# A change to a kernel

A Trainium2 kernel in Tile. Each change is traced through the code before it is run; then its result is given, and at the end why.

## The inputs

From the reference program:

~~~python
kernel_name = 'mk_flamingo_gated_d2_seqx_r2_d0c4ad'
~~~

The reference program's inputs, by name, type and shape:

~~~text
x: float32 [4, 1024, 1024]
ctx_2048: float32 [4, 1024, 1024]
g_xattn: float32 [2]
g_ffn: float32 [2]
L0_ffn_weight: float32 [1024, 1024]
L0_ffn_norm_weight: float32 [1024]
L1_ffn_router_w: float32 [1024, 8]
L1_ffn_Wa: float32 [8, 1024, 128]
L1_ffn_Wb: float32 [8, 128, 1024]
~~~

## The kernel

This version passes the check below. Parts that the changes do not touch are left out, as marked.

~~~python
import math
from contextlib import ExitStack
import concourse.bass as bass
import concourse.tile as tile
from concourse import bass_isa, mybir
from concourse.ap import dram_disjoint_views
from concourse.masks import make_identity, make_upper_triangular
from concourse._compat import with_exitstack
F32 = mybir.dt.float32
BF16 = mybir.dt.bfloat16
I32 = mybir.dt.int32
U32 = mybir.dt.uint32
# ... lines 13 to 16 left out
PSUM = bass.MemoryType.PSUM
DRAM = bass.MemoryType.DRAM
P = 128
D = 1024
NB = D // P
HALF = 512
NE = 8
TOP_K = 2
NC = 2 * NE
ORDERED = {
    mybir.EngineType.PE, mybir.EngineType.DVE, mybir.EngineType.Activation, mybir.EngineType.Pool,
}
W_COL, K_COL, B_COL, XW = D, D + 2, D + 3, D + 4
# ... lines 30 to 38 left out
MAGIC = 1.5 * 2.0**23
# ... lines 40 to 42 left out
def flamingo_kernel(
# ... lines 44 to 48 left out
    g_xattn: bass.AP,
    g_ffn: bass.AP,
    w_t: bass.AP,
    gamma: bass.AP,
    w_router: bass.AP,
    wa: bass.AP,
    wb: bass.AP,
    out: bass.AP,
):
    nc = tc.nc
    B, S, _ = x.shape
    NT = B * S // P
    TPB = S // P
# ... lines 62 to 64 left out
    const = ctx.enter_context(tc.tile_pool(name="const", bufs=1))
    small = ctx.enter_context(tc.tile_pool(name="small", bufs=4))
    dram = ctx.enter_context(tc.tile_pool(name="dram", bufs=1, space=DRAM))
    ident = const.tile([P, P], F32, name="ident")
    make_identity(nc, ident)
# ... lines 70 to 76 left out
    nc.gpsimd.memset(neg_magic, -MAGIC)
# ... lines 78 to 84 left out
    nc.sync.dma_start(gamma_sb, gamma.partition_broadcast(P))
    mean_all = const.tile([P, NT], F32, name="mean_all")
    a_all = const.tile([P, NT], F32, name="a_all")
    amax_all = const.tile([P, NT], F32, name="amax_all")
    w0T = const.tile([P, NB, D], BF16, name="w0T")
    w_scale = const.tile([P, 1], F32, name="w_scale")
    NTOK = NT * P
    LIST = NTOK // P
# ... lines 93 to 98 stand in the diff
    x1_dram = [dram.tile([P, D], F32, name=f"x1_{t}", tag=f"x1_{t}") for t in range(NT)]
    def power(dst, src, exponent):
        nc.gpsimd.tensor_tensor(dst, src, exponent, ALU.pow)
    def mean_var(src, name):
        st = small.tile([P, 2, 6], F32, tag="st", name=f"st_{name}")
        for j in range(2):
            nc.vector.bn_stats(st[:, j, :], src[:, j * HALF : (j + 1) * HALF])
        mv = small.tile([P, 2], F32, tag="mv", name=f"mv_{name}")
        nc.vector.bn_aggr(mv, st.rearrange("p a b -> p (a b)"))
        return mv
    def rsqrt_var(mv, name):
        ve = small.tile([P, 1], F32, tag="ve", name=f"ve_{name}")
        nc.vector.tensor_scalar(ve, mv[:, 1:2], LN_EPS, None, ALU.add)
# ... lines 112 to 114 left out
    def normalize(dst, src, mv, rstd, name, scale=1.0):
        if scale != 1.0:
            k = small.tile([P, 1], F32, tag="lnk", name=f"lnk_{name}")
            nc.vector.tensor_scalar(k, rstd, scale, None, ALU.mult)
        else:
            k = rstd
        nb = small.tile([P, 1], F32, tag="lnb", name=f"lnb_{name}")
        nc.vector.tensor_scalar(nb, mv[:, 0:1], k, -1.0, ALU.mult, ALU.mult)
        nc.scalar.activation(dst, src, AF.Identity, bias=nb, scale=k)
    def cols(k):
        return slice(k * P, (k + 1) * P)
    with ExitStack() as s1:
        w1 = s1.enter_context(tc.tile_pool(name="w1", bufs=2))
        wqp = s1.enter_context(tc.tile_pool(name="wqp", bufs=4))
        ps_t = s1.enter_context(tc.tile_pool(name="ps_t", bufs=2, space=PSUM))
        ps_m = s1.enter_context(tc.tile_pool(name="ps_m", bufs=3, space=PSUM))
# ... lines 131 to 133 left out
        NH = HALF // P
# ... lines 135 to 137 left out
        def total(src, name, mean=None, func=AF.Copy):
            tot = small.tile([P, 1], F32, tag=f"tot{func == AF.Copy}", name=f"tot_{name}")
            if mean is None:
                nc.scalar.activation(junk(), src, func, accum_out=tot)
# ... lines 142 to 144 left out
        class Fp8:
            def scales(self, amax, eps):
# ... lines 147 to 149 left out
                self.up = small.tile([P, NB], F32, tag=f"up{name[0]}", name=f"up_{name}")
# ... lines 151 to 154 left out
                self.down = small.tile([P, NB], F32, tag=f"down{name[0]}", name=f"down_{name}")
# ... lines 156 to 178 left out
        class Media(Fp8):
            def __init__(self, t):
                self.t, self.name = t, f"w{t}"
# ... lines 182 to 184 left out
            def range(self):
                rmax = small.tile([P, NB], F32, tag="rmaxw", name=f"rmax_{self.name}")
                nc.vector.tensor_reduce(
                    rmax, self.c.rearrange("p (b k) -> p b k", k=P), AX.X, ALU.max,
                    apply_absolute_value=True,
                )
                self.amax = small.tile([P, NB], F32, tag="bmax", name=f"bmax_{self.name}")
                nc.gpsimd.partition_all_reduce(self.amax, rmax, P, RED.max)
# ... lines 193 to 195 left out
            def quantize(self):
                self.scales(self.amax, W_EPS)
                self.round(self.c, self.size)
                b, hf, j = self.t // TPB, self.t % TPB // NH, self.t % NH
                if j == 0:
                    wqs[b, hf] = wqp.tile([P, NB, HALF], F32, tag="wq", name=f"wq_{b}_{hf}")
# ... lines 202 to 209 left out
        class Rows(Fp8):
            def __init__(self, t):
                self.t, self.name = t, f"x{t}"
# ... lines 213 to 227 left out
            def normalize(self):
                t = self.t
                nb = small.tile([P, 1], F32, tag="nba", name=f"nb_a{t}")
                nc.vector.tensor_scalar(nb, self.mu, self.rstd, -1.0, ALU.mult, ALU.mult)
                self.h = w1.tile([P, D], F32, tag="h", name=f"h_{t}")
                nc.scalar.activation(self.h, self.x, AF.Identity, bias=nb, scale=self.rstd)
                self.size = w1.tile([P, D], BF16, tag="sizex", name=f"size_{self.name}")
                nc.scalar.activation(self.size, self.x, AF.Abs, bias=nb, scale=self.rstd)
            def range(self):
                self.amax = small.tile([P, NB], F32, tag="amaxx", name=f"amax_{self.name}")
                nc.vector.tensor_reduce(
                    self.amax, self.h.rearrange("p (b k) -> p b k", k=P), AX.X, ALU.max,
                    apply_absolute_value=True,
                )
# ... lines 242 to 247 left out
            def transpose(self):
                self.pt = []
                for g in range(2):
                    pt = ps_t.tile([P, 4, P], F32, tag="pt", name=f"ptx_{self.t}_{g}")
                    for j in range(4):
                        nc.tensor.transpose(pt[:, j, :], self.hd[:, 4 * g + j, :], ident)
                    self.pt.append(pt)
            def take(self):
                self.hT = w1.tile([P, NB, P], F32, tag="hT", name=f"hT_{self.t}")
                for g in range(2):
                    nc.scalar.copy(self.hT[:, 4 * g : 4 * g + 4, :], self.pt[g])
# ... lines 259 to 325 left out
        rows = [Rows(t) for t in range(NT)]
# ... lines 327 to 329 left out
        def step(t):
            near, new, ahead, past = (at(rows, t + i) for i in (1, 2, 3, -1))
# ... lines 332 to 372 left out
            last = t - (NT - TPB)
# ... lines 374 to 389 left out
        with tc.manual_schedule(engines=ORDERED):
# ... lines 391 to 406 left out
            for t in range(1, TPB):
# ... lines 408 to 414 left out
                if t == 2:
                    stats(rows[1])
                elif t == 3:
                    rows[2].load()
                    rows[3].load()
                elif t == 5:
                    rows[1].range()
                    rows[1].quantize()
                    stats(rows[2])
            for t in range(NT):
                step(t)
            rows[NT - 1].residual()
            rows[NT - 1].spread()
            rows[NT - 1].factor()
            rows[NT - 1].extreme()
# ... lines 430 to 437 left out
    aq_all = const.tile([P, NT], F32, name="aq_all")
# ... lines 439 to 442 left out
    before = const.tile([P, P], BF16, name="before")
    make_upper_triangular(nc, before, 1.0, diag=False)
    ones16 = const.tile([P, P], BF16, name="ones16")
    nc.gpsimd.memset(ones16, 1.0)
    unit_i = const.tile([P, NU], I32, name="unit_i")
    nc.gpsimd.iota(unit_i, pattern=[[1, NU]], base=0, channel_multiplier=0)
    unit_f = const.tile([P, NU], F32, name="unit_f")
    nc.vector.tensor_copy(unit_f, unit_i)
    class_f = unit_f[:, 0:NC]
    token = const.tile([P, NT], I32, name="token")
    nc.gpsimd.iota(token, pattern=[[P, NT]], base=0, channel_multiplier=1)
    seen = const.tile([P, NC], BF16, name="seen")
    nc.gpsimd.memset(seen, 0.0)
# ... lines 456 to 468 stand in the diff
    )
    nc.sync.dma_start(list_dram[NROW : NROW + 1, :], nowhere[0:1, 0:P])
    zero = w2.tile([P, XW], F32, tag="u", name="zero", bufs=1)
# ... lines 472 to 478 stand in the diff
        nc.sync.dma_start(xs[t][:, 0:D], x1_dram[t])
    def load_keys(t):
        kvs[t] = w2.tile([P, D], F32, tag="kv", name=f"kv_{t}")
        nc.sync.dma_start(kvs[t], mr[t])
    def load_values(t):
        vTs[t] = w2.tile([P, NB, P], F32, tag="vT", name=f"vT_{t}")
        nc.sync.dma_start(vTs[t].rearrange("p k j -> p (k j)"), vr[t])
    def load_router():
        nc.sync.dma_start(wr_sb, w_router.rearrange("(k p) e -> p k e", p=P))
    def load_expert(e):
        nc.sync.dma_start(wa_sb[:, e, :, :], wa[e].rearrange("(k p) r -> p k r", p=P))
    def halves(hf):
        return slice(hf * HALF, (hf + 1) * HALF)
    class BitLinear:
        def __init__(self, t):
            self.t, self.x = t, xs[t][:, 0:D]
        def scale(self):
            t = self.t
            self.u = w2.tile([P, D], F32, tag="u", name=f"u2_{t}", bufs=1)
            nc.vector.scalar_tensor_tensor(
                self.u, self.x, mean_all[:, t : t + 1], gamma_sb, ALU.subtract, ALU.mult
# ... lines 500 to 505 left out
        def quantize(self):
            nc.vector.tensor_scalar(self.u, self.u, QN, MAGIC, ALU.max, ALU.add)
            self.q = w2.tile([P, D], BF16, tag="q16", name=f"q16_{self.t}", bufs=1)
            nc.scalar.activation(self.q, self.u, AF.Identity, bias=neg_magic)
        def transpose(self):
            self.pt = ps_t.tile([P, NB, P], BF16, tag="pt", name=f"ptq_{self.t}")
            for k in range(NB):
                nc.tensor.transpose(self.pt[:, k, :], self.q[:, k * P : (k + 1) * P], ident16)
            self.qT = w2.tile([P, NB, P], BF16, tag="qT16", name=f"qT16_{self.t}", bufs=1)
            nc.scalar.copy(self.qT, self.pt)
        def product(self, hf):
            cols = halves(hf)
            po = ps_a.tile([P, HALF], F32, tag="acc", name=f"f0_{self.t}_{hf}")
            for k in range(NB):
                nc.tensor.matmul(
                    po, self.qT[:, k, :], w0T[:, k, cols],
                    start=(k == 0), stop=(k == NB - 1),
                )
            self.po = po
        def add(self, hf):
            cols = halves(hf)
            nc.vector.scalar_tensor_tensor(
                self.x[:, cols], self.po, f0_scale, self.x[:, cols], ALU.mult, ALU.add
            )
        def moments(self):
            self.mv = mean_var(self.x, f"c{self.t}")
            self.rstd = rsqrt_var(self.mv, f"c{self.t}")
# ... lines 533 to 538 left out
        def queries(self):
            t = self.t
            qs[t] = w2.tile([P, D], F32, tag="q", name=f"q_{t}")
            nc.scalar.activation(qs[t], self.x, AF.Identity, bias=self.nb, scale=self.k)
    class Softmax:
        def __init__(self, t, mb):
            self.t, self.mb, self.name = t, mb, f"{t}_{mb}"
        def scores(self):
            t, mb, kv = self.t, self.mb, kvs[self.t]
            sc = ps_s.tile([P, D], F32, tag="sc", name=f"sc_{self.name}")
            for nh in range(2):
                nc.tensor.matmul(
                    sc[:, halves(nh)], qs[t][:, mb * P : (mb + 1) * P], kv[:, halves(nh)],
# ... lines 552 to 554 left out
            nc.vector.tensor_reduce(nmax, sc, AX.X, ALU.max, negate=True)
            self.rden = small.tile([P, 1], F32, tag="rden", name=f"rden_{self.name}")
            self.e = w2.tile([P, D], F32, tag="e", name=f"e_{self.name}", bufs=3)
            self.den = small.tile([P, 1], F32, tag="den", name=f"den_{self.name}")
            nc.scalar.activation(self.e, sc, AF.Exp, bias=nmax, accum_out=self.den)
        def total(self):
            nc.vector.reciprocal(self.rden, self.den)
        def weights(self):
            nc.scalar.activation(self.e, self.e, AF.Copy, scale=self.rden)
# ... lines 564 to 576 stand in the diff
                            eT[32 * q : 32 * q + 32, i, :, :],
                            sq[32 * i : 32 * i + 32, q, :, :, :].rearrange(
                                "a k j b -> a k (j b)"
                            ),
                        )
                eTs[t, hf] = eT
    sqs, eTs, avs = {}, {}, {}
    def attend(t, hf, piece):
        if piece == 0:
            avs[t] = ps_v.tile([P, HALF], F32, tag="av", name=f"av_{t}_{hf}")
        eT, po = eTs[t, hf], avs[t]
        for k in (2 * piece, 2 * piece + 1):
            nc.tensor.matmul(
                po.rearrange("p (j i b) -> p j i b", j=4, i=4),
                vTs[t][:, k, :],
                eT[:, :, k, :].rearrange("p i (j b) -> p j i b", j=4),
                start=(k == 0), stop=(k == NB - 1),
            )
    def attended(t, hf):
        cols, x = halves(hf), xs[t]
        nc.vector.scalar_tensor_tensor(
            x[:, cols], avs[t], tg_x1, x[:, cols], ALU.mult, ALU.add
        )
    class Route:
        def __init__(self, t):
            self.t, self.x = t, xs[t]
        def moments(self):
            t = self.t
            self.mv = mean_var(self.x, f"d{t}")
            ve = small.tile([P, 1], F32, tag="ve", name=f"ve_d{t}")
            nc.vector.tensor_scalar(ve, self.mv[:, 1:2], LN_EPS, None, ALU.add)
            self.rstd = self.x[:, K_COL : K_COL + 1]
            power(self.rstd, ve, neg_half)
            self.nrm = small.tile([P, 1], F32, tag="nrm", name=f"nrm_{t}")
            nc.gpsimd.tensor_scalar(
                self.nrm, self.mv[:, 1:2], self.rstd, self.rstd, ALU.mult, ALU.mult
            )
            power(self.nrm, self.nrm, half_c)
            nc.gpsimd.tensor_scalar(
                self.nrm, self.nrm, math.sqrt(D), NORM_EPS, ALU.mult, ALU.max
            )
        def normalize(self):
            t = self.t
            nb = self.x[:, B_COL : B_COL + 1]
            nc.vector.tensor_scalar(nb, self.mv[:, 0:1], self.rstd, -1.0, ALU.mult, ALU.mult)
            self.h = w2.tile([P, D], F32, tag="h", name=f"hm_{t}", bufs=1)
            nc.scalar.activation(
                self.h, self.x[:, 0:D], AF.Identity, bias=nb, scale=self.rstd
            )
        def transpose(self, g):
            if g == 0:
                self.hT = w2.tile([P, NB, P], F32, tag="mT", name=f"hmT_{self.t}", bufs=1)
            self.pt = ps_t.tile([P, 4, P], F32, tag="pt", name=f"pt_hmT_{self.t}_{g}")
            for j in range(4):
                k = 4 * g + j
                nc.tensor.transpose(
                    self.pt[:, j, :], self.h[:, k * P : (k + 1) * P], ident
                )
        def take(self, g):
            nc.scalar.copy(self.hT[:, 4 * g : 4 * g + 4, :], self.pt)
        def logits(self):
            self.pr = ps_a.tile([P, NE], F32, tag="acc", name=f"pr_{self.t}")
            for k in range(NB):
                nc.tensor.matmul(
                    self.pr, self.hT[:, k, :], wr_sb[:, k, :],
                    start=(k == 0), stop=(k == NB - 1),
                )
        def softmax(self):
            t = self.t
            nc.vector.reciprocal(self.nrm, self.nrm)
            lg = small.tile([P, NE], F32, tag="lg", name=f"lg_{t}")
            nc.vector.tensor_scalar(lg, self.pr, self.nrm, None, ALU.mult)
            lmax = small.tile([P, 1], F32, tag="lmax", name=f"lmax_{t}")
            nc.vector.tensor_reduce(lmax, lg, AX.X, ALU.max, negate=True)
            self.pe = small.tile([P, NE], F32, tag="pe", name=f"pe_{t}")
            self.den = small.tile([P, 1], F32, tag="rsum", name=f"rsum_{t}")
            nc.scalar.activation(self.pe, lg, AF.Exp, bias=lmax, accum_out=self.den)
        def choose(self):
# ... lines 655 to 659 left out
            idx = small.tile([P, 8], U32, tag="idx", name=f"idx_{t}")
            nc.vector.max_index(idx, top, pe)
            idf = small.tile([P, TOP_K], F32, tag="idf", name=f"idf_{t}")
            nc.vector.tensor_copy(idf, idx[:, 0:TOP_K])
            wsum = small.tile([P, 1], F32, tag="wsum", name=f"wsum_{t}")
            nc.vector.tensor_tensor(wsum, top[:, 0:1], top[:, 1:2], ALU.add)
# ... lines 666 to 668 left out
            nc.vector.tensor_scalar(rw[:, 2:3], top[:, 0:1], wsum, tg_f1, ALU.mult, ALU.mult)
            i0, i1 = idf[:, 0:1], idf[:, 1:2]
            rise = small.tile([P, 2], F32, tag="rise", name=f"rise_{t}")
            nc.gpsimd.tensor_scalar(rise[:, 0:1], i0, i1, None, ALU.is_lt)
            nc.gpsimd.tensor_scalar(rise[:, 1:2], i0, i1, None, ALU.is_gt)
            kept = small.tile([P, 2], F32, tag="kept", name=f"kept_{t}")
            nc.gpsimd.tensor_scalar(kept, rw[:, 0:2], rise[:, 0:1], None, ALU.mult)
# ... lines 676 to 682 stand in the diff
            nc.gpsimd.tensor_scalar(self.cls[:, 1:2], i0, i1, float(NE), ALU.max, ALU.add)
        def classify(self):
            self.oh = small.tile([P, NC], BF16, tag="oh", name=f"oh_{self.t}")
            for i in range(TOP_K):
                part = slice(i * NE, (i + 1) * NE)
                nc.vector.tensor_scalar(
                    self.oh[:, part], class_f[:, part], self.cls[:, i : i + 1], None,
                    ALU.is_equal,
                )
        def count(self):
            self.pk = ps_t.tile([P, NC], F32, tag="pt", name=f"pk_{self.t}")
            nc.tensor.matmul(self.pk, ones16, seen, start=True, stop=False)
            nc.tensor.matmul(self.pk, before, self.oh, start=False, stop=True)
        def enlist(self):
            t = self.t
            ahead = small.tile([P, NC], F32, tag="ahead", name=f"ahead_{t}")
            nc.vector.tensor_tensor(ahead, self.pk, self.oh, ALU.mult)
            nc.vector.tensor_tensor(seen, seen, self.oh, ALU.add)
            rank = small.tile([P, TOP_K], F32, tag="rank", name=f"rank_{t}")
            nc.vector.tensor_reduce(
                rank, ahead.rearrange("p (i e) -> p i e", i=TOP_K), AX.X, ALU.add
            )
            self.slot = small.tile([P, TOP_K], I32, tag="slot", name=f"slot_{t}")
            nc.vector.scalar_tensor_tensor(
                self.slot, self.cls, float(NTOK), rank, ALU.mult, ALU.add
            )
        def send(self):
# ... lines 710 to 716 stand in the diff
                )
    def step(t, mb, before):
        now = Softmax(t, mb) if 0 <= t < NT else None
        lin, lin2 = lins.get(t + 1), lins.get(t + 2)
        done = t - 1 if 0 < t <= NT else None
        route, listed = routes.get(t - 2), routes.get(t - 3)
        if route and mb == 3:
            route.transpose(0)
            route.take(0)
        if now:
            now.scores()
        if before:
            before.turn()
        if now:
            now.total()
            now.weights()
        if mb == 0:
            if listed:
                listed.count()
            if route:
                attended(t - 2, 1)
                route.moments()
        elif mb == 1:
            if lin:
                lin.product(1)
            if route:
                route.normalize()
            if listed:
                listed.enlist()
            if lin2:
                lin2.scale()
        elif mb == 2:
            if listed:
                listed.send()
            if lin:
                lin.add(1)
            if lin2:
                lin2.clip()
        elif mb == 3:
            if route:
                route.transpose(1)
                route.take(1)
            if lin:
                lin.moments()
        elif mb == 4:
            if done is not None:
                attended(done, 0)
            if lin2:
                lin2.quantize()
        elif mb == 5:
# ... lines 767 to 769 left out
            if route:
                route.softmax()
        elif mb == 6:
            if route:
                route.choose()
        elif mb == 7:
            if route:
                route.classify()
            if lin2:
                lin2.add(0)
        if done is not None:
            attend(done, mb // 4, mb % 4)
            if mb == 7:
                routes[done] = Route(done)
        if mb == 4 and route:
            route.logits()
        elif mb == 5 and lin2:
            lin2.transpose()
        elif mb == 6 and lin2:
            lin2.product(0)
        if mb == 0 and 0 <= t < NT:
            load_values(t)
        if mb == 2 and t + 3 < NT:
            load_rows(t + 3)
            lins[t + 3] = BitLinear(t + 3)
        if mb == 3 and 0 <= t + 1 < NT:
            load_keys(t + 1)
        if mb == 4 and t == 0:
            load_router()
# ... lines 799 to 942 stand in the diff
                )
# ... lines 944 to 987 stand in the diff
]
_OUTS = [((4, 1024, 1024), "float32")]
def kernel(**inputs):
    import numpy as _np
    import concourse.bacc as _bacc
    import concourse.tile as _tile
    from concourse import mybir as _mybir
# ... lines 995 to 1001 left out
    for name in _INS:
        a = _np.ascontiguousarray(inputs[name])
        arrays[f"in_{name}_dram"] = a
        args.append(
            nc.dram_tensor(
                f"in_{name}_dram", a.shape, _mybir.dt.from_np(a.dtype), kind="ExternalInput"
            ).ap()
        )
    for i, (shape, dtype) in enumerate(_OUTS):
        dt = _mybir.dt.from_np(_np.dtype(dtype))
        args.append(nc.dram_tensor(f"out_{i}_dram", shape, dt, kind="ExternalOutput").ap())
# ... lines 1013 to 1016 left out
~~~

## The check

Each version is built for the chip and then run in the instruction-level simulator with its race detector on. The run must end, and the outputs must be finite and agree with the reference within bounds. A version can fail by a data race, a semaphore race, a deadlock, NaN or inf, wrong values, a read of memory that it has not written, or a refusal by the build. The simulator fills memory that was never written with NaN and refuses most reads of bytes that still belong to an earlier tile. Tile gives a tile its slot at its first write; tiles of one tag take their slots in the order in which the code first writes them, while other ready work may be reordered; a deadlock over slots is found when the kernel is built.

## Change 1, to the kernel above

~~~diff
--- before.py
+++ after.py
@@ -93,6 +93,9 @@
     NROW = NC * LIST
     NS = (NTOK + (NE - 1) * (P - 1)) // P
     NU = 2 * NS
+    LATE = 3
+    EARLY = 12
+    assert EARLY <= ((NT - LATE) * P - (NE - 1) * (P - 1)) // P
     x3_dram = dram.tile([NTOK + 1, XW], F32, name="x3")
     x4_dram = dram.tile([NTOK + 1, D], F32, name="x4")
     list_dram = dram.tile([NROW + 1, P], I32, name="lists")
@@ -456,13 +459,15 @@
     wts = ctx.enter_context(tc.tile_pool(name="wts", bufs=1))
     wa_sb = wts.tile([P, NE, NB, P], F32, name="wa_sb")
     wr_sb = wts.tile([P, NB, NE], F32, name="wr_sb")
-    s2 = ExitStack()
-    w2 = s2.enter_context(tc.tile_pool(name="w2", bufs=2))
-    ps_s = s2.enter_context(tc.tile_pool(name="ps_s", bufs=2, space=PSUM))
-    ps_t = s2.enter_context(tc.tile_pool(name="ps_t2", bufs=1, space=PSUM))
-    ps_v = s2.enter_context(tc.tile_pool(name="ps_v", bufs=2, space=PSUM))
-    ps_a = s2.enter_context(tc.tile_pool(name="ps_a", bufs=1, space=PSUM))
-    nowhere = w2.tile([P, NROW], I32, tag="sq", name="nowhere")
+    eT_wb = wts.tile([P, 2, NE // 2 * D], F32, name="eT_wb")
+    eT_all = eT_wb.rearrange("p h (i k j) -> p h i k j", i=4, k=NB)
+    wb_sb = eT_wb.rearrange("p h (e d) -> p (h e) d", d=D)
+    w2 = ctx.enter_context(tc.tile_pool(name="w2", bufs=2))
+    ps_s = ctx.enter_context(tc.tile_pool(name="ps_s", bufs=2, space=PSUM))
+    ps_t = ctx.enter_context(tc.tile_pool(name="ps_t2", bufs=1, space=PSUM))
+    ps_v = ctx.enter_context(tc.tile_pool(name="ps_v", bufs=2, space=PSUM))
+    ps_a = ctx.enter_context(tc.tile_pool(name="ps_a", bufs=1, space=PSUM))
+    nowhere = w2.tile([P, NROW], I32, tag="kv", name="nowhere")
     nc.gpsimd.memset(nowhere, NTOK)
     nc.sync.dma_start(
         list_dram[0:NROW, :].rearrange("(p a) b -> p (a b)", p=P), nowhere
@@ -472,7 +477,10 @@
     nc.gpsimd.memset(zero, 0.0)
     nc.sync.dma_start(x3_dram[NTOK : NTOK + 1, :], zero[0:1, :])
     nc.sync.dma_start(x4_dram[NTOK : NTOK + 1, :], zero[0:1, 0:D])
-    lists = dram_disjoint_views(list_dram, TOP_K)
+    lists = dram_disjoint_views(list_dram, 2 * TOP_K)
+    x3_parts = dram_disjoint_views(x3_dram, 2)
+    def late(t):
+        return int(t >= NT - LATE)
     xs, kvs, qs, vTs = {}, {}, {}, {}
     def load_rows(t):
         xs[t] = w2.tile([P, XW], F32, tag="x", name=f"y_{t}", bufs=6)
@@ -564,13 +572,16 @@
         def turn(self):
             t, hf, j = self.t, self.mb // 4, self.mb % 4
             if j == 0:
-                sqs[t] = w2.tile([P, 4, NB, 4, 32], F32, tag="sq", name=f"sq_{t}_{hf}")
+                sq = w2.tile([P, 4, XW], F32, tag="sq", name=f"sq_{t}_{hf}")
+                sqs[t] = sq.rearrange("p i m -> p (i m)")[:, 0 : 4 * D].rearrange(
+                    "p (q k j b) -> p q k j b", q=4, k=NB, j=4
+                )
             sq = sqs[t]
             nc.vector.transpose(
                 sq[:, :, :, j, :], self.e.rearrange("p (k q a) -> p q k a", k=NB, q=4)
             )
             if j == 3:
-                eT = w2.tile([P, 4, NB, P], F32, tag="eT", name=f"eT_{t}_{hf}")
+                eT = eT_all[:, hf]
                 for i in range(4):
                     for q in range(4):
                         nc.sync.dma_start(
@@ -676,7 +687,7 @@
             moved = small.tile([P, 2], F32, tag="moved", name=f"moved_{t}")
             nc.gpsimd.tensor_scalar(moved, rw[:, 1:3], rise[:, 1:2], None, ALU.mult)
             nc.gpsimd.tensor_tensor(self.x[:, W_COL : W_COL + 2], kept, moved, ALU.add)
-            nc.sync.dma_start(x3_dram[t * P : (t + 1) * P, :], self.x)
+            nc.sync.dma_start(x3_parts[late(t)][t * P : (t + 1) * P, :], self.x)
             self.cls = small.tile([P, TOP_K], F32, tag="cls", name=f"cls_{t}")
             low = self.cls[:, 0:1]
             nc.gpsimd.tensor_scalar(low, i0, i1, None, ALU.min)
@@ -710,7 +721,7 @@
             t = self.t
             for i in range(TOP_K):
                 nc.gpsimd.indirect_dma_start(
-                    lists[i].rearrange("r c -> (r c)").unsqueeze(1),
+                    lists[2 * late(t) + i].rearrange("r c -> (r c)").unsqueeze(1),
                     bass.IndirectOffsetOnAxis(ap=self.slot[:, i : i + 1], axis=0),
                     token[:, t : t + 1],
                     None,
@@ -799,144 +810,184 @@
         elif mb == 4 and 0 < t <= NE:
             load_expert(t - 1)
         return now
-    lins, now, routes = {}, None, {}
-    load_rows(0)
-    lins[0] = BitLinear(0)
-    with tc.manual_schedule(engines=ORDERED):
-        for t in range(-2, NT + 3):
-            for mb in range(NB):
-                now = step(t, mb, now)
-    s2.close()
-    plan = ctx.enter_context(tc.tile_pool(name="plan", bufs=1))
-    wb_sb = plan.tile([P, NE, D], F32, name="wb_sb")
-    for e in range(NE):
-        nc.sync.dma_start(wb_sb[:, e, :], wb[e])
-    idx = plan.tile([P, NU], I32, name="idx")
-    experts = plan.tile([1, NU], I32, name="experts")
-    with ExitStack() as s3:
-        p3 = s3.enter_context(tc.tile_pool(name="p3", bufs=1))
-        ps_p = s3.enter_context(tc.tile_pool(name="ps_p", bufs=1, space=PSUM))
-        def column(name, n=1, dtype=F32, rows=NC):
-            return p3.tile([rows, n], dtype, name=name)
-        upto = column("upto", NC, BF16)
-        make_upper_triangular(nc, upto, 1.0, diag=True)
-        nc.gpsimd.memset(upto[0:NE, NE:NC], 0.0)
-        row_i = column("row_i", dtype=I32, rows=NU)
-        nc.gpsimd.iota(row_i, pattern=[[1, 1]], base=0, channel_multiplier=1)
-        row_f = column("row_f", rows=NU)
-        nc.vector.tensor_copy(row_f, row_i)
-        kind_i, expert_i = column("kind_i", dtype=I32), column("expert_i", dtype=I32)
-        nc.vector.tensor_scalar(kind_i, row_i[0:NC, :], 3, None, ALU.arith_shift_right)
-        nc.vector.tensor_scalar(expert_i, row_i[0:NC, :], NE - 1, None, ALU.bitwise_and)
-        kind = column("kind")
-        nc.vector.tensor_copy(kind, kind_i)
-        vals = column("vals", 3)
-        nc.vector.tensor_copy(vals[:, 1:2], expert_i)
-        nc.vector.memset(vals[:, 2:3], 1.0)
-        count = ps_p.tile([NC, 1], F32, name="count")
-        nc.tensor.matmul(count, seen, ones16[:, 0:1], start=True, stop=True)
-        units = column("units")
-        nc.vector.tensor_scalar(
-            units, count, 1.0 / P, (P - 1) / (2.0 * P), ALU.mult, ALU.add
-        )
-        nc.vector.tensor_scalar(units, units, MAGIC, MAGIC, ALU.add, ALU.subtract)
-        units16 = column("units16", dtype=BF16)
-        nc.vector.tensor_copy(units16, units)
-        ends_ps = ps_p.tile([NC, 1], F32, name="ends_ps")
-        nc.tensor.matmul(ends_ps, upto, units16, start=True, stop=True)
-        ends = column("ends")
-        nc.vector.scalar_tensor_tensor(ends, kind, float(NS), ends_ps, ALU.mult, ALU.add)
-        starts = column("starts")
-        nc.vector.tensor_tensor(starts, ends, units, ALU.subtract)
-        nc.vector.tensor_scalar(
-            vals[:, 0:1], row_f[0:NC, :], float(LIST), starts, ALU.mult, ALU.subtract
-        )
-        of = column("of", NU)
-        nc.vector.tensor_scalar(of, unit_f[0:NC, :], starts, None, ALU.is_ge)
-        nc.vector.scalar_tensor_tensor(
-            of, unit_f[0:NC, :], ends, of, ALU.is_lt, ALU.mult
-        )
-        er = ps_p.tile([1, NU], F32, name="er")
-        nc.tensor.matmul(er, vals[:, 1:2], of, start=True, stop=True)
-        nc.vector.tensor_copy(experts, er)
-        got = ps_p.tile([NU, 3], F32, name="got")
-        nc.tensor.matmul(got, of, vals, start=True, stop=True)
-        rest = column("rest", rows=NU)
-        nc.vector.tensor_scalar(rest, row_f, float(NROW), None, ALU.subtract)
-        base = column("base", rows=NU)
-        nc.vector.tensor_copy(base, got[:, 0:1])
-        rows_f = column("rows_f", rows=NU)
-        nc.vector.scalar_tensor_tensor(rows_f, got[:, 2:3], rest, base, ALU.mult, ALU.add)
-        rows = column("rows", dtype=I32, rows=NU)
-        nc.vector.tensor_scalar(rows, rows_f, float(NROW), None, ALU.add)
-        lists_i = column("lists_i", P, I32, rows=NU)
-        nc.gpsimd.indirect_dma_start(
-            lists_i, None, list_dram[:, :], bass.IndirectOffsetOnAxis(ap=rows[:, :1], axis=0)
-        )
-        lists_f = column("lists_f", P, rows=NU)
-        nc.vector.tensor_copy(lists_f, lists_i)
-        pl = ps_p.tile([P, NU], F32, name="pl")
-        nc.tensor.transpose(pl, lists_f, ident[0:NU, 0:NU])
-        nc.vector.tensor_copy(idx, pl)
-    w3 = ctx.enter_context(tc.tile_pool(name="w3", bufs=2))
-    ps_d = ctx.enter_context(tc.tile_pool(name="ps_d", bufs=2, space=PSUM))
-    ps_t3 = ctx.enter_context(tc.tile_pool(name="ps_t3", bufs=2, space=PSUM))
-    ps_u = ctx.enter_context(tc.tile_pool(name="ps_u", bufs=2, space=PSUM))
+    plans = ctx.enter_context(tc.tile_pool(name="plans", bufs=1))
+    upto = plans.tile([NC, NC], BF16, name="upto")
+    make_upper_triangular(nc, upto, 1.0, diag=True)
+    nc.gpsimd.memset(upto[0:NE, NE:NC], 0.0)
+    row_i = plans.tile([P, 1], I32, name="row_i")
+    nc.gpsimd.iota(row_i, pattern=[[1, 1]], base=0, channel_multiplier=1)
+    row_f = plans.tile([P, 1], F32, name="row_f")
+    nc.vector.tensor_copy(row_f, row_i)
+    kind = plans.tile([NC, 1], F32, name="kind")
+    nc.vector.tensor_scalar(kind, row_f[0:NC, :], float(NE), None, ALU.is_ge)
+    ecol = plans.tile([NC, 1], F32, name="ecol")
+    nc.vector.scalar_tensor_tensor(
+        ecol, kind, -float(NE), row_f[0:NC, :], ALU.mult, ALU.add
+    )
+    expert = plans.tile([NC, P], F32, name="expert")
+    nc.gpsimd.memset(expert, 0.0)
+    nc.vector.tensor_scalar(expert, expert, ecol, None, ALU.add)
+    class Plan:
+        def __init__(self, name, n, classes, earlier=None):
+            self.name, self.n, self.nc, self.earlier = name, n, classes, earlier
+            self.idx = self.tile("idx", P, n, I32)
+            self.experts = self.tile("experts", 1, n, I32)
+        def tile(self, name, rows, cols=1, dtype=F32):
+            return plans.tile([rows, cols], dtype, name=f"{name}_{self.name}")
+        def measure(self):
+            n, e = self.nc, self.earlier
+            count = ps_a.tile([n, 1], F32, tag="acc", name=f"count_{self.name}")
+            nc.tensor.matmul(count, seen[:, 0:n], ones16[:, 0:1], start=True, stop=True)
+            half = (P - 1) / (2.0 * P)
+            u = self.tile("units", n)
+            nc.vector.tensor_scalar(u, count, 1.0 / P, half if e else -half, ALU.mult, ALU.add)
+            nc.vector.tensor_scalar(u, u, MAGIC, MAGIC, ALU.add, ALU.subtract)
+            if e:
+                nc.vector.tensor_tensor(u[0 : e.nc, :], u[0 : e.nc, :], e.taken, ALU.subtract)
+            self.units = u
+            self.units16 = self.tile("units16", n, dtype=BF16)
+            nc.vector.tensor_copy(self.units16, u)
+        def place(self):
+            n, e = self.nc, self.earlier
+            ends_ps = ps_a.tile([n, 1], F32, tag="acc", name=f"ends_ps_{self.name}")
+            nc.tensor.matmul(ends_ps, upto[0:n, 0:n], self.units16, start=True, stop=True)
+            ends, starts = self.tile("ends", n), self.tile("starts", n)
+            nc.vector.scalar_tensor_tensor(
+                ends, kind[0:n, :], float(NS - EARLY), ends_ps, ALU.mult, ALU.add
+            )
+            nc.vector.tensor_tensor(starts, ends, self.units, ALU.subtract)
+            self.vals = self.tile("vals", n, 2)
+            nc.vector.memset(self.vals[:, 1:2], 1.0)
+            nc.vector.tensor_scalar(
+                self.vals[:, 0:1], row_f[0:n, :], float(LIST), starts, ALU.mult, ALU.subtract
+            )
+            if e:
+                nc.vector.tensor_tensor(
+                    self.vals[0 : e.nc, 0:1], self.vals[0 : e.nc, 0:1], e.taken, ALU.add
+                )
+            self.of = self.tile("of", n, self.n)
+            nc.vector.tensor_scalar(self.of, unit_f[0:n, 0 : self.n], starts, None, ALU.is_ge)
+            nc.vector.scalar_tensor_tensor(
+                self.of, unit_f[0:n, 0 : self.n], ends, self.of, ALU.is_lt, ALU.mult
+            )
+            if not e:
+                first = self.tile("first", n)
+                nc.vector.tensor_scalar(first, starts, float(self.n), None, ALU.min)
+                self.taken = self.tile("taken", n)
+                nc.vector.tensor_scalar(
+                    self.taken, ends, float(self.n), first, ALU.min, ALU.subtract
+                )
+        def find(self):
+            n, m = self.nc, self.n
+            er = ps_a.tile([P, m], F32, tag="acc", name=f"er_{self.name}")
+            nc.tensor.matmul(er, expert[0:n, :], self.of, start=True, stop=True)
+            nc.vector.tensor_copy(self.experts, er[0:1, :])
+            if not self.earlier:
+                self.wrow = self.tile("wrow", P, m, I32)
+                nc.vector.tensor_scalar(self.wrow, er, float(P), row_f, ALU.mult, ALU.add)
+            got = ps_a.tile([m, 2], F32, tag="acc", name=f"got_{self.name}")
+            nc.tensor.matmul(got, self.of, self.vals, start=True, stop=True)
+            rest, base = self.tile("rest", m), self.tile("base", m)
+            nc.vector.tensor_scalar(rest, row_f[0:m, :], float(NROW), None, ALU.subtract)
+            nc.vector.tensor_copy(base, got[:, 0:1])
+            rows_f = self.tile("rows_f", m)
+            nc.vector.scalar_tensor_tensor(rows_f, got[:, 1:2], rest, base, ALU.mult, ALU.add)
+            rows = self.tile("rows", m, dtype=I32)
+            nc.vector.tensor_scalar(rows, rows_f, float(NROW), None, ALU.add)
+            self.lists = self.tile("lists_i", m, P, I32)
+            src = list_dram if self.earlier else lists[0]
+            nc.gpsimd.indirect_dma_start(
+                self.lists, None, src[:, :], bass.IndirectOffsetOnAxis(ap=rows[:, :1], axis=0)
+            )
+        def list(self):
+            m = self.n
+            lists_f = self.tile("lists_f", m, P)
+            nc.vector.tensor_copy(lists_f, self.lists)
+            pl = ps_t.tile([P, m], F32, tag="pt", name=f"pl_{self.name}")
+            nc.tensor.transpose(pl, lists_f, ident[0:m, 0:m])
+            nc.vector.tensor_copy(self.idx, pl)
+    early = Plan("early", EARLY, NE)
+    rest = Plan("rest", NU - EARLY, NC, early)
     out_rows = out.rearrange("b s d -> (b s) d")
+    wb_rows = wb.rearrange("e r d -> (e r) d")
     sums = dram_disjoint_views(x4_dram, NS) + dram_disjoint_views(out_rows, NS)
+    arena = {}
     class Unit:
         def __init__(self, s):
             self.s, self.i = s, s // NS
+            self.plan, self.j = (early, s) if s < EARLY else (rest, s - EARLY)
         def spots(self):
-            return bass.IndirectOffsetOnAxis(ap=idx[:, self.s : self.s + 1], axis=0)
+            return bass.IndirectOffsetOnAxis(ap=self.plan.idx[:, self.j : self.j + 1], axis=0)
         def gather(self):
-            self.x = w3.tile([P, XW], F32, tag="xg", name=f"xg_{self.s}", bufs=12)
-            nc.gpsimd.indirect_dma_start(self.x, None, x3_dram[:, :], self.spots())
+            j = self.j % 10
+            if self.plan is early or j < 6:
+                self.x = w2.tile([P, XW], F32, tag="x", name=f"xg_{self.s}", bufs=6)
+            else:
+                self.x = arena["x"][:, j - 6, :]
+            src = x3_parts[0][0 : (NT - LATE) * P] if self.plan is early else x3_dram
+            nc.gpsimd.indirect_dma_start(self.x, None, src[:, :], self.spots())
             self.to = self.x[:, 0:D]
         def resume(self):
             if self.i:
-                self.to = w3.tile([P, D], F32, tag="to", name=f"to_{self.s}", bufs=3)
+                tag = ("vT", "vT", "mT")[self.s % 3]
+                bufs = 1 if tag == "mT" else 2
+                self.to = w2.tile([P, D], F32, tag=tag, name=f"to_{self.s}", bufs=bufs)
                 nc.gpsimd.indirect_dma_start(self.to, None, x4_dram[:, :], self.spots())
         def normalize(self):
-            self.h = w3.tile([P, D], F32, tag="hg", name=f"hg_{self.s}", bufs=3)
+            self.h = w2.tile([P, D], F32, tag="kv", name=f"hg_{self.s}")
             nc.scalar.activation(
                 self.h, self.x[:, 0:D], AF.Identity,
                 bias=self.x[:, B_COL : B_COL + 1], scale=self.x[:, K_COL : K_COL + 1],
             )
         def transpose(self):
             s = self.s
-            self.hT = w3.tile([P, NB, P], F32, tag="hgT", name=f"hgT_{s}")
-            for g in range(2):
-                pt = ps_t3.tile([P, 4, P], F32, tag="pt", name=f"pt_hg_{s}_{g}")
+            self.hT = w2.tile([P, NB, P], F32, tag="q", name=f"hgT_{s}")
+            if self.plan is early:
+                pt = ps_s.tile([P, NB, P], F32, tag="sc", name=f"pt_hg_{s}")
+                pts = [pt[:, 0:4, :], pt[:, 4:8, :]]
+            else:
+                pts = [
+                    pool.tile([P, 4, P], F32, tag=tag, name=f"pt_hg_{s}_{tag}")
+                    for pool, tag in ((ps_t, "pt"), (ps_a, "acc"))
+                ]
+            for g, pt in enumerate(pts):
                 for j in range(4):
                     k = 4 * g + j
                     nc.tensor.transpose(pt[:, j, :], self.h[:, k * P : (k + 1) * P], ident)
                 nc.scalar.copy(self.hT[:, 4 * g : 4 * g + 4, :], pt)
         def choose(self):
-            s = self.s
-            self.e = nc.vector.value_load(experts[0:1, s : s + 1], min_val=0, max_val=NE - 1)
-            self.wa = w3.tile([P, NB, P], F32, tag="wag", name=f"wag_{s}")
+            j = self.j
+            self.e = nc.vector.value_load(
+                self.plan.experts[0:1, j : j + 1], min_val=0, max_val=NE - 1
+            )
+            self.wa = arena["w"][:, self.s % 2, 0:D].rearrange("p (k r) -> p k r", k=NB)
             nc.vector.tensor_copy(
-                self.wa.rearrange("p k r -> p (k r)"),
+                arena["w"][:, self.s % 2, 0:D],
                 wa_sb[:, bass.ds(self.e, 1), :, :].rearrange("p o k r -> p (o k r)"),
             )
+            self.wb = arena["w"][:, 2 + self.s % 2, 0:D]
         def fetch(self):
-            self.wb = w3.tile([P, D], F32, tag="wbg", name=f"wbg_{self.s}")
-            nc.vector.tensor_copy(
-                self.wb, wb_sb[:, bass.ds(self.e, 1), :].rearrange("p o d -> p (o d)")
-            )
+            if self.plan is early:
+                nc.gpsimd.indirect_dma_start(
+                    self.wb, None, wb_rows,
+                    bass.IndirectOffsetOnAxis(ap=early.wrow[:, self.j : self.j + 1], axis=0),
+                )
+            else:
+                nc.vector.tensor_copy(
+                    self.wb, wb_sb[:, bass.ds(self.e, 1), :].rearrange("p o d -> p (o d)")
+                )
         def down(self):
             s = self.s
-            po = ps_d.tile([P, P], F32, tag="dn", name=f"dn_{s}")
+            po = ps_v.tile([P, P], F32, tag="av", name=f"dn_{s}")
             for k in range(NB):
                 nc.tensor.matmul(
                     po, self.wa[:, k, :], self.hT[:, k, :],
                     start=(k == 0), stop=(k == NB - 1),
                 )
-            self.yT = w3.tile([P, P], F32, tag="ygT", name=f"ygT_{s}")
+            self.yT = w2.tile([P, P], F32, tag="yT", name=f"ygT_{s}")
             nc.scalar.copy(self.yT, po)
         def up(self):
-            po = ps_u.tile([P, D], F32, tag="up", name=f"up_{self.s}")
+            po = ps_s.tile([P, D], F32, tag="sc", name=f"up_{self.s}")
             for hf in range(2):
                 nc.tensor.matmul(
                     po[:, halves(hf)], self.yT, self.wb[:, halves(hf)], start=True, stop=True
@@ -944,44 +995,132 @@
             self.po = po
         def finish(self):
             s, i = self.s, self.i
-            o = w3.tile([P, D], F32, tag="og", name=f"og_{s}", bufs=3)
+            o = w2.tile([P, D], F32, tag="e", name=f"og_{s}", bufs=3)
             nc.vector.scalar_tensor_tensor(
                 o, self.po, self.x[:, W_COL + i : W_COL + i + 1], self.to, ALU.mult, ALU.add
             )
             nc.gpsimd.indirect_dma_start(
-                sums[s], self.spots(), o, None,
-                bounds_check=NTOK - 1, oob_is_err=False,
+                sums[s], self.spots(), o, None, bounds_check=NTOK - 1, oob_is_err=False,
             )
     us = [Unit(s) for s in range(NU)]
-    AHEAD = 10
+    def nothing():
+        pass
+    def tail(before):
+        t = NT - 1
+        listed, last = routes[t - 2], routes[t - 1]
+        before.turn()
+        arena["w"] = w2.tile([P, 4, XW], F32, tag="sq", name="arena_w")
+        attended(t - 1, 1)
+        last.moments()
+        attend(t, 0, 0)
+        listed.count()
+        attend(t, 0, 1)
+        last.normalize()
+        listed.enlist()
+        listed.send()
+        us[2].gather()
+        attend(t, 0, 2)
+        last.transpose(0)
+        last.take(0)
+        attend(t, 0, 3)
+        last.transpose(1)
+        last.take(1)
+        attended(t, 0)
+        arena["x"] = w2.tile([P, 4, XW], F32, tag="sq", name="arena_x")
+        attend(t, 1, 0)
+        last.logits()
+        us[0].normalize()
+        us[1].normalize()
+        attend(t, 1, 1)
+        last.softmax()
+        us[0].choose()
+        us[1].choose()
+        us[0].fetch()
+        attend(t, 1, 2)
+        last.choose()
+        attend(t, 1, 3)
+        last.classify()
+        attended(t, 1)
+        for e in range(NE):
+            nc.sync.dma_start(wb_sb[:, e, :], wb[e])
+        routes[t] = Route(t)
+        routes[t].moments()
+        us[0].transpose()
+        last.count()
+        last.enlist()
+        last.send()
+        us[1].transpose()
+        us[0].down()
+        routes[t].normalize()
+        us[2].normalize()
+    def hooks(s):
+        h = [nothing] * 4
+        r = routes[NT - 1]
+        if s == 0:
+            h[3] = lambda: (r.transpose(0), r.take(0))
+        elif s == 1:
+            h[1] = lambda: (r.transpose(1), r.take(1))
+            h[3] = r.logits
+        elif s == 2:
+            h[0] = r.softmax
+            h[1] = r.choose
+            h[3] = r.classify
+        elif s == 3:
+            h[1] = lambda: (r.count(), r.enlist(), r.send())
+            h[2] = rest.measure
+        elif s == 4:
+            h[1] = rest.place
+            h[3] = rest.find
+        elif s == 6:
+            h[1] = rest.list
+        return h
+    lins, now, routes = {}, None, {}
+    load_rows(0)
+    lins[0] = BitLinear(0)
     with tc.manual_schedule(engines=ORDERED):
-        for u in us[0:AHEAD]:
-            u.gather()
-        for u in us[0:3]:
-            u.normalize()
-        for u in us[0:2]:
-            u.choose()
-            u.transpose()
-        us[0].down()
-        us[0].fetch()
+        for t in range(-2, NT):
+            for mb in range(NB):
+                if t == NT - 1 and mb == 4:
+                    early.find()
+                now = step(t, mb, now)
+                if t == NT - 1:
+                    if mb == 2:
+                        early.measure()
+                    elif mb == 3:
+                        early.place()
+                    elif mb == 6:
+                        early.list()
+                        us[0].gather()
+                        us[1].gather()
+        tail(now)
+        done = 3
         for s, u in enumerate(us):
-            if s + AHEAD < NU:
-                us[s + AHEAD].gather()
+            begin, first, second, end = hooks(s)
+            begin()
+            ahead = s + 4 if s < EARLY else min(s + 9, done + 2)
+            for a in us[done : ahead]:
+                a.gather()
+            done = max(done, min(ahead, NU))
+            if s + 1 < NU and us[s + 1].plan is early:
+                us[s + 1].fetch()
             if s + 1 < NU and s != NS - 1:
                 us[s + 1].resume()
             if s == NS:
                 u.resume()
             if s + 1 < NU:
                 us[s + 1].down()
+            first()
             if s + 2 < NU:
                 us[s + 2].choose()
                 us[s + 2].transpose()
+            second()
             if s + 3 < NU:
                 us[s + 3].normalize()
-            if s + 1 < NU:
+            if s + 1 < NU and us[s + 1].plan is rest:
                 us[s + 1].fetch()
             u.up()
             u.finish()
+            end()
 _INS = [
     "x", "ctx_2048", "ctx_2048_t", "g_xattn", "g_ffn", "L0_ffn_weight_t", "L0_ffn_norm_weight",
     "L1_ffn_router_w", "L1_ffn_Wa", "L1_ffn_Wb",
~~~

### Trace

1. Hunks in order.
 - Constants: LATE=3, EARLY=12 and an assert.
 - Pools: `eT_wb` in wts, viewed as `eT_all` and `wb_sb`; w2 and the PSUM pools stay open; `nowhere` moves to tag kv.
 - Views: four for lists, two for x3.
 - `turn`: sq has shape [P,4,XW]; eT is a fixed half.
 - Route: x3 and list writes choose a view by `late(t)`.
 - Plan class with early (12 units) and rest (64); Unit reuses tags x, kv, q, vT, mT, e, sc, av, pt, acc, plus an arena in tag sq.
 - `tail`, `hooks` and a new main loop.

2. Constants. NT=32, NTOK=4096, LIST=32, NROW=512, NS=4985//128=38, NU=76. The assert needs 12 <= (29*128-889)//128 = 22, which holds.

3. Which tokens has `early.measure` counted? It runs after step(31,2). `listed` is route 28, enlisted at mb 1 and sent at mb 2, so `seen` covers tiles 0..28, or 3712 tokens. `late(28)` is 0 and `late(29)` is 1, so every counted entry with i=0 went through `lists[0]`, the view that `early.find` reads.

4. Could an early unit hold a slot not yet written? The offset `-half` = -127/256 makes rounding a floor: remainder 127 gives k+0.496, which rounds to k, and remainder 0 gives k-0.496, also k. Only full units are taken, and at least 22 exist. Late ranks lie past those units, so concurrent writes to `lists[2]` touch other bytes. All indices are below 3712, inside `x3_parts[0][0 : (NT - LATE) * P]`.

5. Rest arithmetic. Ceil units minus `e.taken`; row = class*32 - starts + taken + j. For kind 1, `float(NS - EARLY)` = 26, and 26+38=64 is rest's size. Unit 38 has j=26, which agrees with `self.i = s // NS`. Unused columns give row NROW, hence NTOK, hence the zero rows of x3 and x4. `rest.find` reads all of `list_dram` and is emitted at s=4, after `r.send()` at s=3.

6. eT without rotation. Half 0 of tile t is written by the turn inside step(t,4); its former contents are read by `attend(t-1,0,...)` in step(t,0..3). Half 1 is written in step(t+1,0), after the reads in step(t,4..7). Tile's access history orders each DMA behind those matmuls. The wb loads into the same bytes follow the last `attend(t, 1, 3)`; their first reader is `us[12].fetch()` at s=11, so early fetches come from DRAM through `wrow` = e*128+p.

7. Tag sq. The flattened tile sliced to 4096 keeps the old q,k,j,b order. `arena_w` is first written by `us[0].choose()` and can take sq(31,0), whose DMAs were emitted in step(31,4). `arena_x` is first written by `us[18].gather()`, with sq(31,1) long consumed. The wa slice s%2 is overwritten by choose(s+2), after down(s) one trip earlier; the wb slice is overwritten by fetch(s+1), after up(s-1).

8. Tag x, six slots. At the first gathers tiles 26..29 have passed choose; 30 and 31 live on. xg_0..xg_2 fit before the loop, and xg_3 fits at s=0. At s=1, xg_4 can use tile 30's slot. At s=2 `us[5].gather()` stands on Pool before `r.choose`, which alone frees tile 31's slot. Does Pool wait on itself?

9. xg_0 was released by `u.finish()` at s=0 and xg_1 at s=1, both emitted earlier. Slots come from the free pool, not a fixed rotation, so xg_5 has a slot and the cycle does not form. Later, at s=13, gathers 17 and 18 leave tag-x live units 13..17; at s=16, the live units are 16,17,22,23,24. Arena slice 0 is refilled by unit 28 at s=20, after unit 18 finished.

10. Other tags.
 - kv: hg_2 follows `us[0].transpose()`, and hg_{s+3} follows the transpose of s+1.
 - q: hgT_{s+2} follows down(s).
 - to: units 38, 39, 40 use mT, vT, vT, with at most two live.
 - The order in `tail` is count, enlist, `last.transpose(0)`, so the single pt slot is freed first.
 - acc: pr is read by softmax before the next acc user; er and got are drained by DVE copies in turn.

11. PSUM: sc 2x4 KiB, pt 2, av 2x2, acc 2 makes 16 KiB, eight banks, unchanged. No Pool instruction added reads PSUM: `er`, `got` and `pl` are drained by DVE.

12. SBUF. Visible bytes:
 - const about 23,400.
 - wts 65,792.
 - w2: 8192+24768+4128+2048+8192+2048+8192+12288+32896+4096+4096+1024 = 111,968.
 - plans about 4,400.
 That is near 205,500 before the `small` pool, against about 212,800. `small`, with some 55 tags of four 32-byte slots, adds about 7,000. The sum lands almost on the limit, but several const and small lines are left out, so no overflow follows from the printed lines. The growth over the earlier phase is about 5.5 KB.

13. Indirect operands: offsets are I32 [P,1] columns (or [m,1] for rows), written by DVE before use; `wb_rows` has 1024 rows and the maximum index is 7*128+127=1023. A gather writes all XW columns of its slice, so the columns K, B and W are defined. The scatters into `sums` keep their disjoint views, and `resume` reads `x4_dram` behind all those into `x4_dram`.

14. Forecast. No ordering, value or deadlock fault was found. The riskiest new access is the early gather of x3 while late tiles are still being written; `x3_parts[late(t)][t * P : (t + 1) * P, :]` and the slice to 3712 rows close it. The remaining doubt is SBUF space, which cannot be totalled. A pass is expected; a build refusal is the next likeliest result.

Verdict before the run: it passes the check (chance of passing: 71 in 100).

### Result

The version passed the check.

## Why change 1 passed

A near version produced NaN or inf:

~~~text
output 0 (4, 1024, 1024): relative error nan (under 2e-2 is asked for); farthest at (3, 640, 0): nan for -1.1188119649887085; 131072 of 4194304 elements are not finite
~~~

From that version to this one:

~~~diff
--- before.py
+++ after.py
@@ -1008,5 +1008,5 @@
     def tail(before):
         t = NT - 1
-        last = routes[t - 1]
+        listed, last = routes[t - 2], routes[t - 1]
         before.turn()
         arena["w"] = w2.tile([P, 4, XW], F32, tag="sq", name="arena_w")
@@ -1014,6 +1014,9 @@
         last.moments()
         attend(t, 0, 0)
+        listed.count()
         attend(t, 0, 1)
         last.normalize()
+        listed.enlist()
+        listed.send()
         us[2].gather()
         attend(t, 0, 2)
~~~

The new loop stops at `for t in range(-2, NT)`, where the old one ran to `NT + 3`. In `step`, `listed` is `routes.get(t - 3)`, so the last trip, t=31, counts, enlists and sends route 28. It also takes route 29 through `choose` and `classify`. Listing route 29 is left to `tail`: `listed, last = routes[t - 2], routes[t - 1]`, then `listed.count()`, `listed.enlist()`, `listed.send()`. Route 30 is sent by `last.send()` and route 31 by the hook at s=3.

The near version lacked the route 29 lines. Its message fits exactly: (3, 640) is token 3·1024+640 = 3712 = 29·128, and 131072 = 128·1024 is one whole tile. Those tokens entered neither `seen` nor the lists, so no unit scattered their `out` rows, which kept the simulator's NaN fill.

The deciding rule comes from the code: only tokens in the lists are scattered to `out`. The NaN fill is the check's stated behaviour. The restored order is also sound: `listed.count()` reads `seen` after tile 28's enlist, and tile 29 is enlisted before `last.count()` and `rest.measure`. The old loop listed route 29 at t=32.

On a chip. No chip run of this version is shown, and a pass in the simulator leaves that open.

The trace in hindsight. Steps 3 to 5 decided the list arithmetic; recounts give NS=38, 3712 early tokens, 64 rest units and offset 26. The trace stopped short of the place where the near version breaks: step 3 ends at tile 28, and step 10 quotes "count, enlist" only for the pt slot. Step 5 names tile 31's `r.send()` at s=3, but no step walks tiles 29 and 30 to their `send` calls, although the shortened loop drops three trips. Step 9's reliance on "the free pool" was borne out, since the build found no slot deadlock. Step 12 rested on left-out lines; the pass settles that SBUF space suffices.

To carry over. When a pipelined loop loses its drain trips and hand-written tail code replaces them, list every stage of each of the last tiles and find the line that now runs it. Here a tile that is never listed leaves its output rows unwritten.
